# A change to a kernel

A Trainium2 kernel in raw Bass. Each change is traced through the code before it is run; then its result is given, and at the end why.

## The kernel

This version passes the check below. Parts that the changes do not touch are left out, as marked.

~~~python
from contextlib import ExitStack
import concourse.bass as bass
from concourse import mybir
from concourse.alu_op_type import AluOpType as ALU
F32 = mybir.dt.float32
I32 = mybir.dt.int32
BF16 = mybir.dt.bfloat16
ACT = mybir.ActivationFunctionType
AX = mybir.AxisListType
N = 128
C = 32
G, S = 4, 32
NC = N * C
GC = G * C
BANK = 512
# ... lines 16 to 19 left out
E0, K0, H0 = 16, 8, 128
SEG = N // E0
SEGI = N // SEG
SEGT = SEGI * N
E3 = 8
SLOTS = 4
HALF_ROWS = G * C // 2
# ... lines 27 to 34 left out
NCH_N = N // CHUNK
NS_N = NCH_N // STREAMS
STREAM_ORDER = ((0, 1), (1, 0))
ROWCH = N // CHUNK
ROWS_S = ROWCH // STREAMS
GENERAL_ROUNDS = G * NCH - 1
GENERAL_SCANS = ROWCH - 1
EPS, EPS_C = 1e-5, 1e-6
TRIS = ("L0", "L1", "L3")
# ... lines 44 to 50 stand in the diff
SCAN_TOL = 2.0 * FIXED_TOL
PAR = {}
_at = 0
for _name, _count in (
    [(f"{l}_w", 160) for l in ("L0", "L1", "L3")] + [(f"{l}_wo", 32) for l in ("L0", "L1", "L3")]
    + [(f"{l}_{v}", 1) for l in ("L0", "L1", "L3") for v in ("lnw", "lnb", "low", "lob")]
    + [("gate", E0), ("gate_b", 1), ("conv", TAPS * C)]
    + [(f"{l}_{v}", n) for l in ("R1", "R2") for v, n in (("W", C), ("VT", C), ("gamma", 1), ("beta", 1))]
    + [("router", E3), ("expert", E3 * C)]
# ... lines 60 to 65 left out
for _name, _count in ([(f"{l}_b", 160) for l in ("L0", "L1", "L3")] + [(f"{l}_bo", 32) for l in ("L0", "L1", "L3")]
                      + [("router_b", E3), ("expert_b", E3 * C)]):
# ... lines 68 to 70 left out
class Stage:
    def __init__(self, name, src, dst, scratch, eps, e2):
        self.name, self.s, self.at = name, {}, {}
        self.src, self.dst, self.scratch = src, dst, scratch
        self.eps, self.e2 = eps, e2
# ... lines 76 to 80 left out
def build(nc, x_d, par_d, row_d, mask_d, w1_d, w2_d, w2l_d, out_d):
    with ExitStack() as ctx:
        def sb(name, shape, dt=F32):
            return ctx.enter_context(nc.sbuf_tensor(name, shape, dt))
        def sem(name):
            return ctx.enter_context(nc.semaphore(name))
        XR = sb("x_rows", [N, NC])
        XC = sb("x_cols", [N, NC])
        Z = sb("z", [N, NC])
        SQR = sb("squares", [N, NC])
        ZT = sb("z_t", [GC, S, N])
        AB = sb("ab", [N, 2 * NC])
# ... lines 93 to 95 left out
        TMP = sb("tmp", [N, 2, 2 * BANK])
        par = sb("par", [GC, NPAR])
        row = sb("row", [1, NROW])
# ... lines 99 to 101 left out
        ident = sb("ident", [N, N])
        d32 = sb("d32", [N, C])
        d16 = sb("d16", [N, E0])
        e16 = sb("e16", [E0, SEG, E0])
        m4 = sb("m4", [N, G])
        m2 = sb("m2", [N, 2])
# ... lines 108 to 110 left out
        same16 = sb("same16", [N, SEG, E0])
        shift = sb("shift", [N, N])
        eps = sb("eps", [N, 4])
# ... lines 114 to 122 left out
        gate_cent = sb("gate_cent", [GC, E0])
        fold = sb("fold", [GC, GC])
        gw = sb("gw", [GC, 2, N])
        PSUM = ctx.enter_context(nc.psum_tensor("psum", [N, 8 * BANK], F32))
        def bank(b, cols=BANK, n=1):
            return PSUM[:, b * BANK:b * BANK + (n - 1) * BANK + cols]
        def blocks(t):
            return t[:, 0:NC].rearrange("p (g s c) -> p g s c", g=G, s=S)
        def pcol(name, rows=GC):
            a, n = PAR[name]
            return par[0:rows, a:a + n]
# ... lines 134 to 139 left out
        par_in = sem("par_in")
# ... lines 141 to 145 left out
        families = {
            "norm": "moments:8 std:8 rstd:8 centred:8 z:8",
            "scale": "moments:8 std:8 rstd:8 z:8",
            "turn": "zt_ps:8 zt:8",
            "weights": "w_half:4 w_dve:4 w_pe:1",
            "ones": "one:8",
            "tri": "zt_ps:8 zt:8 proj:32 sig:32 gate:32 lin:32 k_ps:8 k_act:4 k_dve:4 kt_ps:8 kt:8"
                   " o_ps:8 o_sq:8 o_sum:8 o_std:8 o_rstd:8 o_rg:8 o_mul:8 xg:8 xb:8 done:8",
            "turn_x": "ps:8 act:4 dve:4",
            "rec": "w_sum:1 w_cent:1 w_half:2 w_dve:1 w_pe:1 wx_ps:8 wx:8 bn:4 bnc:2 bn_ps:3 std1:1 bnw:5 step_ps:56 step_y0:29 step_y1:29 edge_ps:2"
                   " edge:3 chk:4 chk_ps:1 flag:2 y_ps:8 done:8",
        }
        shared = {}
        def stage(name, kinds, own="", src=None, dst=None, scratch=None, eps=0, e2=0.0):
            L = Stage(name, src, dst, scratch, eps, e2)
            for kind in kinds.split():
                if kind not in shared:
                    shared[kind] = [0, {}]
                    for word in families[kind].split():
                        shared[kind][1][word.split(":")[0]] = sem(f"{kind}_{word.split(':')[0]}")
                before, sems = shared[kind]
                shared[kind][0] += 1
                for word in families[kind].split():
                    key, n = word.split(":")
                    L.s[key], L.at[key] = sems[key], before * int(n)
            for key in own.split():
                L.s[key], L.at[key] = sem(f"{name}_{key}"), 0
            return L
# ... lines 174 to 176 left out
        t0 = stage("L0", "norm weights ones tri", "bt_ps bt_act bt_dve", src=XC, scratch=XR, eps=0, e2=EPS)
        f0 = stage("F0", "scale turn", "w_gate w_dve lg_ps lg_act pad best top neg cand_ps cand fin mk_ps mk sel exp esum tot_ps tot w wt_ps"
                   " wt_act wt_dve pool_ps pl plt_ps plt h_ps h o_ps outm_ps outm y_ps done", src=XC, eps=1, e2=0.0)
        t1 = stage("L1", "norm weights ones tri", src=XC, scratch=XR, eps=0, e2=EPS)
        r1 = stage("R1", "scale turn rec", "g_ps g_y0 g_y1 g_edge_ps g_edge g_turned", src=XC, eps=1, e2=0.0)
        v1 = stage("V1", "turn_x", src=XC, dst=XR)
        sc = stage("SC", "norm turn", "pads w_dve w_pool conv row0 row1 kept size chk chk_ps flag g_conv g_row0 g_row1 g_turned"
                   " y_ps done", src=XR, eps=2, e2=0.0)
# ... lines 185 to 191 stand in the diff
        t0.ready = X_LOADED
        f0.ready = x_chunks(t0)
        t1.ready = [[(f0.s["done"], min(2 * (q % 4) + 2 + SEGI * (q // 4), SEGI // 2))] for q in range(Q)]
        r1.ready = x_chunks(t1)
        v1.ready = x_done(r1)
        sc.ready = [turned(v1)] * Q
        v2.ready = x_done(sc)
        r2.ready = [turned(v2)] * Q
        t3.ready = x_chunks(r2)
        f3.ready = x_chunks(t3)
        for L in (t0, t1, t3, f3):
            L.function = ACT.Sigmoid
        f0.function = ACT.Exp
        f0.outputs_of, r1.outputs_of = t0, t1
        t3.banks_free = x_done(r2)
        f3.early_banks_free = [(t3.s["o_mul"], t3.at["o_mul"] + S // 4 - 2)]
        f3.banks_free = [(t3.s["o_mul"], t3.at["o_mul"] + S // 4)]
# ... lines 209 to 212 left out
        def over_c(t):
            return t.unsqueeze(3).to_broadcast([N, SQ, G, C])
# ... lines 215 to 219 left out
        def ln_dve_step(dve, L, u):
            X4 = by_block(L.src) if L is sc else blocks(L.src).rearrange("p g s c -> p s g c")
# ... lines 222 to 232 left out
            if 0 <= before < Q:
                r, c = slice(SQ * before, SQ * u), last_channel(L)
# ... lines 235 to 239 left out
                dve.tensor_tensor(Z4[:, r, :, 0:c], X4[:, r, :, 0:c],
                                  ln_moment(before, 1).unsqueeze(3).to_broadcast([N, SQ, G, c]), ALU.subtract)\
                    .then_inc(L.s["centred"], 1)
        def ln_act_step(act, L, u):
            STD, _ = ln_parts()
            q = u
            if 0 <= q < Q:
                act.wait_ge(L.s["moments"], L.at["moments"] + q + 1)
                act.activation(STD[:, q], ln_moment(q, 2), ACT.Sqrt, bias=eps[:, L.eps:L.eps + 1],
                               scale=(1.0 + L.e2) / C).then_inc(L.s["std"], 1)
                if q == Q - 1 and L.function is not None:
# ... lines 251 to 260 left out
        def ln_pool_step(pool, L, u):
            q = u - 1
            if 0 <= q < Q:
# ... lines 264 to 273 left out
                pool.tensor_tensor(Z4[:, r, :, 0:c], values[:, r, :, 0:c],
                                   RSTD[:, q].unsqueeze(3).to_broadcast([N, SQ, G, c]), ALU.mult).then_inc(L.s["z"], 1)
# ... lines 276 to 293 left out
        def turn_pe(pe, L, b, src, ps="zt_ps", act="zt_act", dve="zt_dve"):
# ... lines 295 to 299 left out
        def turn_copy(eng, L, b, dst, done, ps="zt_ps"):
            eng.wait_ge(L.s[ps], L.at[ps] + b + 1)
            if b % 2:
                eng.tensor_copy(dst, bank(b % 2)).then_inc(L.s[done], 1)
            else:
                eng.activation(dst, bank(b % 2), ACT.Copy).then_inc(L.s[done], 1)
# ... lines 306 to 324 left out
        def consts_pool(pool):
            pool.memset(ident[:, :], 0.0).then_inc(const_pool, 1)
# ... lines 327 to 333 left out
            for k, v in enumerate((EPS_C * EPS, EPS, EPS_C)):
                pool.memset(eps[:, k:k + 1], v).then_inc(const_pool, 1)
# ... lines 336 to 339 left out
        def consts_dve(dve):
            dve.wait_ge(const_pool, POOL_CONSTS)
            i3 = ident[:, :]
            dve.tensor_reduce(d32[:, :], i3.rearrange("p (g c) -> p c g", g=G), AX.X, ALU.add).then_inc(const_dve, 1)
            dve.tensor_reduce(m4[:, :], i3.rearrange("p (g c) -> p g c", g=G), AX.X, ALU.add).then_inc(const_dve, 1)
            dve.tensor_reduce(d16[:, :], i3.rearrange("p (s e) -> p e s", e=E0), AX.X, ALU.add).then_inc(const_dve, 1)
            dve.tensor_reduce(m8[:, :], i3.rearrange("p (s e) -> p s e", e=E0), AX.X, ALU.add).then_inc(const_dve, 1)
# ... lines 347 to 351 left out
            dve.tensor_tensor(cent[:, :], cent[:, :], ident[:, :], ALU.add).then_inc(const_dve, 1)
            dve.tensor_scalar(same32[:, :, :], d32[:, :].unsqueeze(1).to_broadcast(g_c), 1.0 / G, None, ALU.mult)\
                .then_inc(const_dve, 1)
            dve.tensor_copy(same16[:, :, :], d16[:, :].unsqueeze(1).to_broadcast([N, SEG, E0])).then_inc(const_dve, 1)
            dve.tensor_copy(e16[:, :, :], d16[0:E0, :].unsqueeze(1).to_broadcast([E0, SEG, E0])).then_inc(const_dve, 1)
# ... lines 357 to 359 left out
            dve.tensor_tensor(fold[:, :], fold[:, :], ident[:, :], ALU.add).then_inc(const_dve, 1)
            dve.tensor_tensor(m2[:, :], m4[:, 0:2], m4[:, 2:4], ALU.add).then_inc(const_dve, 1)
# ... lines 362 to 371 left out
        def tri_weights1_dve(dve, L):
# ... lines 373 to 378 left out
            dve.tensor_tensor(wotmp[l][:, 0:GC].rearrange("p (g c) -> p g c", g=G),
                              wotmp[l][:, GC:].unsqueeze(1).to_broadcast([GC, G, C]),
                              m4[:, :].unsqueeze(2).to_broadcast([GC, G, C]), ALU.mult).then_inc(sm, 1)
        def tri_weights2_dve(dve, L):
            l, sm = L.name, L.s["w_dve"]
            dve.wait_ge(L.s["w_pe"], L.at["w_pe"] + 1)
            dve.wait_ge(const_dve, DVE_CONSTS)
            dve.tensor_tensor(wp[l][:, :, :], bank(L.wbank)[:, 0:5 * C].unsqueeze(1).to_broadcast([GC, 2, 5 * C]),
                              m2[:, :].unsqueeze(2).to_broadcast([GC, 2, 5 * C]), ALU.mult).then_inc(sm, 1)
# ... lines 388 to 390 left out
            if L is t0:
                dve.tensor_copy(gate_cent[:, :], bank(L.wbank)[:, 320:320 + E0]).then_inc(f0.s["w_gate"], 1)
        def tri_weights_pe(pe, L):
# ... lines 394 to 402 left out
            fold_biases(pe, bank(L.wbank)[:, 0:5 * C], scaled[l][:, :], prow(f"{l}_b"), lnb_at[l][:, :], pcol(f"{l}_w", C))\
                .then_inc(L.s["w_pe"], 1)
        TRI_LN = 5
        KB = [2, 3, 4, 5]
# ... lines 407 to 412 left out
        def tri_pe(pe, L):
            l = L.name
            def project(s):
# ... lines 416 to 418 left out
                for h in range(2):
                    rows = slice(h * HALF_ROWS, (h + 1) * HALF_ROWS)
# ... lines 421 to 424 left out
            for b in range(S // 4):
                turn_z_pe(pe, L, b)
                if b == ahead:
                    pe.wait_ge(L.s["w_dve"], L.at["w_dve"] + TRI_W)
# ... lines 429 to 450 left out
            def out_project(b):
# ... lines 452 to 454 left out
                for k in range(4):
                    for h in range(2):
                        rows = slice(h * HALF_ROWS, (h + 1) * HALF_ROWS)
# ... lines 458 to 474 left out
        def k_copy(eng, L, b):
            eng.wait_ge(L.s["k_ps"], L.at["k_ps"] + b + 1)
            out = Z[:, :].rearrange("p (s g c) -> p c g s", g=G, c=C)[:, 4 * b:4 * b + 4]
            src = bank(KB[b % 4]).rearrange("p (c g s) -> p c g s", c=4, g=G)
            if b % 2:
                eng.tensor_copy(out, src).then_inc(L.s["k_dve"], 1)
            else:
                eng.activation(out, src, ACT.Copy).then_inc(L.s["k_act"], 1)
        def tri_act(act, L, after):
            for s in range(S):
                act.wait_ge(L.s["proj"], L.at["proj"] + s + 1)
                act.activation(GATE[:, s * GC:(s + 1) * GC].rearrange("p (h g c) -> p h g c", h=2, g=2),
                               slot(s)[:, :, :, 4 * C:], ACT.Sigmoid).then_inc(L.s["gate"], 1)
                if s >= SLOTS:
                    act.wait_ge(L.s["lin"], L.at["lin"] + s - SLOTS + 1)
                act.activation(SIG[:, s % SLOTS, :].rearrange("p (h g w) -> p h g w", h=2, g=2),
                               slot(s)[:, :, :, 0:2 * C], ACT.Sigmoid).then_inc(L.s["sig"], 1)
# ... lines 492 to 501 left out
            def out_deviation(b):
                act.wait_ge(L.s["o_sum"], L.at["o_sum"] + b + 1)
                act.activation(stats[:, 0, 16 * b:16 * b + 16], stats[:, 2, 16 * b:16 * b + 16], ACT.Sqrt,
                               bias=eps[:, 1:2], scale=1.0 / C).then_inc(L.s["o_std"], 1)
# ... lines 506 to 536 left out
        def tri_dve(dve, L, after):
# ... lines 538 to 567 left out
            def out_gate(b):
                dve.wait_ge(L.s["o_rg"], L.at["o_rg"] + b + 1)
                if b >= 2:
                    dve.wait_ge(L.s["done"], L.at["done"] + b - 1)
                dve.tensor_tensor(TMP[:, b % 2, 0:BANK].rearrange("p (s h f) -> p h s f", s=4, h=2),
                                  o_bank(b)[:, :, :, 0, :],
                                  GATE[:, b * BANK:(b + 1) * BANK].rearrange("p (s h f) -> p h s f", s=4, h=2), ALU.mult)\
# ... lines 575 to 584 left out
        def tri_pool(pool, L, after):
            X4 = blocks(L.src)
            XB = L.scratch
            pool.wait_ge(L.s["w_dve"], L.at["w_dve"] + TRI_W)
# ... lines 589 to 592 left out
            for t in range(TRI_LN + LN_STEPS if after else S // 4 + 4):
                b = t - 3
                if 0 <= b < S // 4:
                    pool.wait_ge(L.s["o_rstd"], L.at["o_rstd"] + b + 1)
                    g = GATE[:, b * BANK:(b + 1) * BANK].rearrange("p (n c) -> p n c", c=C)
                    pool.tensor_tensor(g, g, stats[:, 3, 16 * b:16 * b + 16].unsqueeze(2).to_broadcast([N, 16, C]),
                                       ALU.mult).then_inc(L.s["o_rg"], 1)
                b = t - 4
                if 0 <= b < S // 4:
                    pool.wait_ge(L.s["o_mul"], L.at["o_mul"] + b + 1)
                    pool.tensor_tensor(X4[:, :, 4 * b:4 * b + 4, :].rearrange("p g s c -> p s g c"),
                                       XB[:, b * BANK:(b + 1) * BANK].rearrange("p (s g c) -> p s g c", s=4, g=G),
                                       TMP[:, b % 2, 0:BANK].rearrange("p (s g c) -> p s g c", s=4, g=G), ALU.add)\
                        .then_inc(L.s["done"], 1)
                if after:
                    ln_pool_step(pool, after, t - TRI_LN)
        def turn_x_pe(pe, V):
            src = V.src[:, :].rearrange("p (n c) -> p c n", c=C)
            wait_all(pe, V.ready)
            for b in range(C // 4):
                if b >= 4:
                    pe.wait_ge(V.s["dve" if b % 2 else "act"], V.at["dve" if b % 2 else "act"] + b // 2 - 1)
                for k in range(4):
                    m = pe.transpose(bank(b % 4)[:, k * N:(k + 1) * N], src[:, 4 * b + k, :], ident[:, :])
                m.then_inc(V.s["ps"], 1)
        def turn_x_copy(eng, V, odd):
            dst = V.dst[:, :].rearrange("p (n c) -> p c n", c=C)
            for b in range(odd, C // 4, 2):
                eng.wait_ge(V.s["ps"], V.at["ps"] + b + 1)
                src = bank(b % 4).rearrange("p (c n) -> p c n", c=4)
                if odd:
                    eng.tensor_copy(dst[:, 4 * b:4 * b + 4, :], src).then_inc(V.s["dve"], 1)
                else:
                    eng.activation(dst[:, 4 * b:4 * b + 4, :], src, ACT.Copy).then_inc(V.s["act"], 1)
        LOG = AB[:, 0:SEGT + K0]
        REPL = AB[:, SEGT + K0:2 * (SEGT + K0)]
        PROB = SQR[:, 0:SEGT]
        WGT = SQR[:, SEGT:2 * SEGT]
        WT = GATE[:, 0:SEGI * N].rearrange("p (i f) -> p i f", i=SEGI)
        PM = TMP[:, 0, 0:SEG * C].rearrange("p (s c) -> p s c", s=SEG)
        best = sb("best", [N, 4 * K0])
        top = sb("top", [N, 6, K0])
# ... lines 635 to 641 stand in the diff
        o2 = sb("o2", [C, SEG, E0])
        outm = sb("outm", [N, SEG, C])
        def f0_weights_dve(dve):
            v = gw[:, :, :].rearrange("p q (b r e) -> p q b r e", b=G, r=2)
            dve.wait_ge(f0.s["w_gate"], f0.at["w_gate"] + 1)
            for q in range(2):
                dve.tensor_tensor(v[:, q, :, q, :], gate_cent[:, :].unsqueeze(1).to_broadcast([GC, G, E0]),
                                  m4[:, :].unsqueeze(2).to_broadcast([GC, G, E0]), ALU.mult).then_inc(f0.s["w_dve"], 1)
        def f0_pe(pe):
            L = f0
            pe.wait_ge(L.s["w_dve"], L.at["w_dve"] + 2)
# ... lines 653 to 663 left out
            pe.wait_ge(L.s["top"], L.at["top"] + 1)
            for s in range(SEG):
                m = pe.matmul(bank(6)[0:E0, s * K0:(s + 1) * K0], ident[:, s * E0:(s + 1) * E0], top[:, 0, :],
# ... lines 667 to 680 left out
            for b in range(SEGI // 4):
# ... lines 682 to 684 left out
                for k in range(4):
                    i = 4 * b + k
                    m = pe.transpose(bank(2 + b % 2)[:, k * N:(k + 1) * N], WGT[:, i * N:(i + 1) * N], ident[:, :])
                m.then_inc(L.s["wt_ps"], 1)
                if b == 1:
                    pe.wait_ge(L.s["esum"], L.at["esum"] + 1)
                    pe.matmul(bank(6)[:, 256:257], same16[:, :, :], small[:, 4:5], start=True, stop=True)\
                        .then_inc(L.s["tot_ps"], 1)
                if b >= 1:
# ... lines 694 to 705 stand in the diff
                m = pe.matmul(bank(6)[0:C, 320 + e:321 + e], w2[:, e, :], hid[:, 1, e:e + 1], start=True, stop=True)
            m.then_inc(L.s["o_ps"], 1)
            pe.wait_ge(L.s["plt"], L.at["plt"] + 2)
            pe.matmul(bank(6)[:, 352:352 + C], o2[:, :, :], ident[0:C, 0:C], start=True, stop=True).then_inc(L.s["outm_ps"], 1)
            pe.wait_ge(L.s["outm"], L.at["outm"] + 1)
            for V, count in ((t1, TRI_W), (t3, TRI_W), (f3, 2), (r1, 1), (r2, 1)):
                pe.wait_ge(V.s["w_dve"], V.at["w_dve"] + count)
            for b in range(SEGI // 2):
                if b >= 4:
                    pe.wait_ge(L.s["done"], L.at["done"] + b - 3)
# ... lines 716 to 720 left out
        def f0_act(act):
            L = f0
            for b in range(4):
                act.wait_ge(L.s["lg_ps"], L.at["lg_ps"] + b + 1)
                act.activation(LOG[:, b * BANK:(b + 1) * BANK], bank(AS_FREED[b]), ACT.Identity, bias=pcol("gate_b"))\
                    .then_inc(L.s["lg_act"], 1)
            act.wait_ge(L.s["neg"], L.at["neg"] + 1)
            act.activation(PROB, LOG[:, 0:SEGT], ACT.Exp, bias=small[:, 0:1], accum_out=small[:, 1:2])\
                .then_inc(L.s["exp"], 1)
            act.wait_ge(L.s["mk"], L.at["mk"] + 2)
            act.activation(small[:, 3:4], small[:, 6:7], ACT.Exp, bias=top[:, 0, 0:1], scale=-1.0)\
                .then_inc(L.s["exp"], 1)
            warm_table(act, ACT.Gelu)
            for b in range(0, SEGI // 4, 2):
# ... lines 735 to 746 stand in the diff
                dve.wait_ge(L.s["lg_act"], L.at["lg_act"] + b + 1)
                dve.max(best[:, b * K0:(b + 1) * K0], LOG[:, b * BANK:(b + 1) * BANK]).then_inc(L.s["best"], 1)
            dve.wait_ge(L.s["best"], L.at["best"] + 4)
# ... lines 750 to 756 stand in the diff
            dve.wait_ge(L.s["cand"], L.at["cand"] + 1)
            dve.max(cand[:, 1, 0:K0], cand[:, 0, 0:nk]).then_inc(L.s["fin"], 1)
            dve.wait_ge(L.s["fin"], L.at["fin"] + 1)
            dve.match_replace(out=cand[:, 2, 0:nk], in_to_replace=cand[:, 1, 0:K0], in_values=cand[:, 0, 0:nk],
                              imm_value=-3.0 * FAR).then_inc(L.s["fin"], 1)
            dve.wait_ge(L.s["fin"], L.at["fin"] + 2)
            dve.tensor_tensor(cand[:, 3, 0:nk], cand[:, 2, 0:nk], cand[:, 0, 0:nk], ALU.not_equal).then_inc(L.s["fin"], 1)
            dve.tensor_copy(cand[:, 3, nk:nk + 1], cand[:, 1, 0:1]).then_inc(L.s["fin"], 1)
            dve.wait_ge(L.s["mk_ps"], L.at["mk_ps"] + 1)
            seg = TMP[:, 1, 0:nk].rearrange("p (s k) -> p s k", s=SEG)
            dve.tensor_tensor(seg, bank(7, nk).rearrange("p (s k) -> p s k", s=SEG),
                              m8[:, :].unsqueeze(2).to_broadcast([N, SEG, K0]), ALU.mult).then_inc(L.s["mk"], 1)
            dve.tensor_copy(small[:, 6:7], bank(7)[:, nk:nk + 1]).then_inc(L.s["mk"], 1)
            dve.wait_ge(L.s["mk"], L.at["mk"] + 1)
            dve.tensor_reduce(top[:, 1, :], seg.rearrange("p s k -> p k s"), AX.X, ALU.add).then_inc(L.s["sel"], 1)
            dve.wait_ge(L.s["sel"], L.at["sel"] + 1)
            dve.tensor_tensor(top[:, 2, :], top[:, 1, :], top[:, 0, :], ALU.mult).then_inc(L.s["sel"], 1)
            dve.tensor_scalar(top[:, 3, :], top[:, 1, :], -1.0, FAR, ALU.add, ALU.mult).then_inc(L.s["sel"], 1)
            dve.wait_ge(L.s["sel"], L.at["sel"] + 3)
            dve.tensor_tensor(top[:, 4, :], top[:, 2, :], top[:, 3, :], ALU.add).then_inc(L.s["sel"], 1)
            dve.wait_ge(L.s["sel"], L.at["sel"] + 4)
            dve.match_replace(out=REPL, in_to_replace=top[:, 4, :], in_values=LOG, imm_value=-3.0 * FAR)\
# ... lines 779 to 781 left out
            for b in range(SEGI // 4):
                cols = slice(b * BANK, (b + 1) * BANK)
                dve.scalar_tensor_tensor(out=WGT[:, cols], in0=REPL[:, cols], scalar=-2.0 * FAR, in1=PROB[:, cols],
                                         op0=ALU.is_lt, op1=ALU.mult).then_inc(L.s["w"], 1)
            dve.wait_ge(L.s["exp"], L.at["exp"] + 2)
            dve.tensor_tensor(small[:, 4:5], small[:, 1:2], small[:, 3:4], ALU.mult).then_inc(L.s["esum"], 1)
            for b in range(1, SEGI // 4, 2):
                dve.wait_ge(L.s["wt_ps"], L.at["wt_ps"] + b + 1)
                dve.tensor_copy(WT[:, 4 * b:4 * b + 4, :], bank(2 + b % 2)).then_inc(L.s["wt_dve"], 1)
                if b == 1:
                    dve.wait_ge(L.s["tot_ps"], L.at["tot_ps"] + 1)
                    dve.reciprocal(small[:, 2:3], bank(6)[:, 256:257]).then_inc(L.s["tot"], 1)
                    dve.wait_ge(L.s["tot"], L.at["tot"] + 1)
                    dve.tensor_tensor(small[:, 5:6], small[:, 2:3], small[:, 3:4], ALU.mult).then_inc(L.s["tot"], 1)
                    later_weights_dve(dve)
            dve.wait_ge(L.s["pool_ps"], L.at["pool_ps"] + 1)
            own = m8[:, :].unsqueeze(2).to_broadcast([N, SEG, C])
            dve.wait_ge(L.s["tot"], L.at["tot"] + 2)
            dve.scalar_tensor_tensor(out=PM, in0=bank(7)[:, 128:128 + SEG * C].rearrange("p (s c) -> p s c", s=SEG),
                                     scalar=small[:, 5:6], in1=own, op0=ALU.mult, op1=ALU.mult)\
                .then_inc(L.s["pl"], 1)
            dve.wait_ge(L.s["pl"], L.at["pl"] + 1)
            dve.tensor_reduce(pool32[:, :], PM.rearrange("p s c -> p c s"), AX.X, ALU.add).then_inc(L.s["pl"], 1)
# ... lines 805 to 814 stand in the diff
            dve.wait_ge(L.s["outm_ps"], L.at["outm_ps"] + 1)
            dve.scalar_tensor_tensor(out=outm[:, :, :], in0=bank(6)[:, 352:352 + C].unsqueeze(1).to_broadcast([N, SEG, C]),
                                     scalar=small[:, 5:6], in1=own, op0=ALU.mult, op1=ALU.mult)\
                .then_inc(L.s["outm"], 1)
            xi = XC[:, :].rearrange("p (s i c) -> p i s c", s=SEG, i=SEGI)
            for b in range(SEGI // 2):
                dve.wait_ge(L.s["y_ps"], L.at["y_ps"] + b + 1)
                for k in range(2):
                    x = xi[:, 2 * b + k]
                    i = dve.tensor_tensor(x, x, bank(2 + b % 4)[:, k * SEG * C:(k + 1) * SEG * C]
                                          .rearrange("p (s c) -> p s c", s=SEG), ALU.add)
                i.then_inc(L.s["done"], 1)
# ... lines 827 to 842 left out
        for L in (r1, r2):
            rec_w[L.name] = {k: sb(f"{L.name}_{k}", [GC, GC]) for k in ("wbd", "wraw", "vt")}
            rec_w[L.name] |= {"wbn": wbn, "wbnt": wbnt}
        def rec_weights1_dve(dve, L):
            W, w = rec_w[L.name], pcol(f"{L.name}_W")
            g_c = [GC, G, C]
            groups = m4[:, :].unsqueeze(2).to_broadcast(g_c)
            dve.tensor_reduce(w_cent[:, 0:1], w, AX.X, ALU.add).then_inc(L.s["w_sum"], 1)
            dve.tensor_tensor(W["vt"][:, :].rearrange("p (g c) -> p g c", g=G),
                              pcol(f"{L.name}_VT").unsqueeze(1).to_broadcast(g_c), groups, ALU.mult).then_inc(L.s["w_half"], 1)
            dve.wait_ge(L.s["w_sum"], L.at["w_sum"] + 1)
            dve.tensor_scalar(w_cent[:, 1:], w, float(C), w_cent[:, 0:1], ALU.mult, ALU.subtract).then_inc(L.s["w_cent"], 1)
            dve.wait_ge(L.s["w_cent"], L.at["w_cent"] + 1)
            dve.scalar_tensor_tensor(out=W["wbd"][:, :].rearrange("p (g c) -> p g c", g=G),
                                     in0=w_cent[:, 1:].unsqueeze(1).to_broadcast(g_c), scalar=1.0 / C, in1=groups,
                                     op0=ALU.mult, op1=ALU.mult).then_inc(L.s["w_half"], 1)
        def rec_weights2_dve(dve, L):
            dve.wait_ge(L.s["w_pe"], L.at["w_pe"] + 1)
            dve.tensor_copy(rec_w[L.name]["wraw"][:, :], bank(L.wbank)[:, L.wcol:L.wcol + GC]).then_inc(L.s["w_dve"], 1)
        def rec_weights_pe(pe, L):
            pe.wait_ge(L.s["w_half"], L.at["w_half"] + 2)
            pe.transpose(bank(L.wbank)[:, L.wcol:L.wcol + GC], rec_w[L.name]["wbd"][:, :], ident[:, :])\
                .then_inc(L.s["w_pe"], 1)
# ... lines 866 to 872 left out
        def rec_pe(pe, L):
            W = rec_w[L.name]
            def turn_y(b):
                for s in range(4 * b, 4 * b + 4):
                    m = pe.transpose(bank(4 + b % 4)[:, s % 4 * N:(s % 4 + 1) * N], Y[:, 1:, s], ident[:, :])
                return m
            pe.wait_ge(L.s["w_dve"], L.at["w_dve"] + 1)
# ... lines 880 to 896 left out
            pe.transpose(bank(6)[:, 0:GC], W["wbn"][:, :], ident[:, :]).then_inc(L.s["bn_ps"], 1)
# ... lines 898 to 917 left out
            pe.transpose(bank(1)[0:1, 0:GC], mv[:, 10:11], ident[:, :]).then_inc(L.s["chk_ps"], 1)
# ... lines 919 to 941 left out
            for b in range(4, S // 4):
                pe.wait_ge(L.s["done"], L.at["done"] + b - 3)
                turn_y(b).then_inc(L.s["y_ps"], 1)
        def rec_act(act, L):
            act.wait_ge(L.s["bnc"], L.at["bnc"] + 1)
            act.activation(mv[:, 6:7], mv[:, 5:6], ACT.Sqrt, bias=eps[:, 1:2]).then_inc(L.s["std1"], 1)
# ... lines 948 to 977 left out
        def rec_dve(dve, L, after):
# ... lines 979 to 986 left out
            dve.tensor_tensor(mv[:, 2:3], mv[:, 0:1], bank(6, 1), ALU.subtract).then_inc(L.s["bn"], 1)
# ... lines 988 to 990 left out
            dve.tensor_tensor(mv[:, 4:5], mv[:, 3:4], mv[:, 1:2], ALU.add).then_inc(L.s["bn"], 1)
# ... lines 992 to 1000 left out
            dve.tensor_tensor(mv[:, 9:10], pcol(f"{L.name}_beta"), mv[:, 11:12], ALU.subtract).then_inc(L.s["bnw"], 1)
# ... lines 1002 to 1011 left out
            dve.tensor_tensor(moved[:, 1:, :], inner, old[:, :, :], ALU.subtract).then_inc(L.s["chk"], 1)
            dve.tensor_tensor(moved[:, 0, 1:], Y[:, N, 0:S - 1], Y[:, 0, 1:], ALU.subtract).then_inc(L.s["chk"], 1)
            dve.wait_ge(L.s["edge_ps"], L.at["edge_ps"] + 2)
            dve.tensor_tensor(moved[:, 0, 0:1], bank(0, 1), Y[:, 0, 0:1], ALU.subtract).then_inc(L.s["chk"], 1)
# ... lines 1016 to 1030 left out
            for b in range(1 + LN_STEPS if after else S // 4):
                if b < S // 4:
                    dve.wait_ge(L.s["y_ps"], L.at["y_ps"] + b + 1)
                    x = X4[:, :, 4 * b:4 * b + 4, :].rearrange("p g s c -> p s g c")
                    dve.tensor_tensor(x, x, bank(4 + b % 4).rearrange("p (s g c) -> p s g c", s=4, g=G), ALU.add)\
                        .then_inc(L.s["done"], 1)
# ... lines 1037 to 1046 left out
        def scan_weights_pool(pool):
            pool.memset(toep[:, :, :, :], 0.0).then_inc(sc.s["w_dve"], 1)
            pool.wait_ge(sc.s["w_dve"], sc.at["w_dve"] + 1)
# ... lines 1050 to 1071 left out
        def scan_pe(pe):
# ... lines 1073 to 1085 left out
            for r, (first, steps, before) in enumerate(ROUNDS):
# ... lines 1087 to 1090 left out
                for k in range(steps):
                    for h in range(STREAMS):
                        pe.wait_ge(L.s[f"row{h}"], L.at[f"row{h}"] + before + k + 1)
                        step(first + k, h).then_inc(L.s["conv"], 1)
# ... lines 1095 to 1101 left out
            pe.matmul(bank(1)[0:1, 0:GC], mv[:, 10:11], ident[:, :], start=False, stop=True).then_inc(L.s["chk_ps"], 1)
# ... lines 1103 to 1120 left out
            for b in range(4, NB // 4):
                pe.wait_ge(L.s["done"], L.at["done"] + b - 3)
                turn_rows(b).then_inc(L.s["y_ps"], 1)
        def scan_dve(dve):
            L = sc
            dve.wait_ge(L.s["zt"], L.at["zt"] + NB // 4)
            def row_step(off, h):
                return dve.scalar_tensor_tensor(
                    out=scan_rows(SCN[:, :, 1:1 + NB], off + 1, h),
                    in0=bank(2 + h, ROWS_S * NB).rearrange("p (k n) -> p k n", n=NB), scalar=0.0,
                    in1=scan_rows(RIN, off, h), op0=ALU.max, op1=ALU.add)
            for h in range(STREAMS):
                dve.wait_ge(L.s[f"row{h}"], L.at[f"row{h}"] + 1)
            for r, (first, steps, before) in enumerate(ROUNDS):
# ... lines 1135 to 1139 left out
                for k in range(steps):
                    for h in range(STREAMS):
                        dve.wait_ge(L.s["conv"], L.at["conv"] + 2 * (before + k) + h + 1)
                        row_step(first + k, h).then_inc(L.s[f"row{h}"], 1)
# ... lines 1144 to 1151 left out
            dve.tensor_tensor(differ.rearrange("p (k n) -> p k n", n=NB), kept, ends, ALU.subtract)\
# ... lines 1153 to 1168 left out
            for b in range(NB // 4):
                dve.wait_ge(L.s["y_ps"], L.at["y_ps"] + b + 1)
                x = XR[:, b * BANK:(b + 1) * BANK]
                dve.tensor_tensor(x, x, bank(4 + b % 4), ALU.add).then_inc(L.s["done"], 1)
        wr = sb("wr", [GC, G, E3])
        we = sb("we", [GC, 2, E3 * C])
        rank = sb("rank", [N, E3], BF16)
        NE = N * E3
        RT = [AB[:, k * NE:(k + 1) * NE].rearrange("p (n e) -> p n e", e=E3) for k in range(8)]
        M1, M2, DIF, W1S, W2S = (SQR[:, k * N:(k + 1) * N] for k in range(5))
        ranks16 = sb("ranks16", [N, 2, N, E3], BF16)
        rmax16 = sb("rmax16", [N, 2, N], BF16)
        RANK1, RANK2, R1M, R2M = ranks16[:, 0], ranks16[:, 1], rmax16[:, 0], rmax16[:, 1]
        EPAIRS = S // 2
# ... lines 1183 to 1189 stand in the diff
                return PSUM[:, 4 * BANK:6 * BANK].rearrange("p (g e c) -> p e g c", g=G, e=E3)
            return PSUM[:, 0:G * BANK].rearrange("p (g f) -> p g f", g=G)[:, :, 0:E3 * C]\
                .rearrange("p g (e c) -> p e g c", e=E3)
        F3_COLS = E3 + E3 * C
        def f3_weights_pool(pool):
            for e in range(E3):
                pool.memset(rank[:, e:e + 1], float(E3 - e)).then_inc(f3.s["rank"], 1)
        def f3_weights_dve(dve):
            L = f3
            dve.wait_ge(L.s["w_pe"], L.at["w_pe"] + 1)
            src = bank(L.wbank)
            dve.tensor_tensor(wr[:, :, :], src[:, 0:E3].unsqueeze(1).to_broadcast([GC, G, E3]),
                              m4[:, :].unsqueeze(2).to_broadcast([GC, G, E3]), ALU.mult).then_inc(L.s["w_dve"], 1)
            dve.tensor_tensor(we[:, :, :], src[:, E3:F3_COLS].unsqueeze(1).to_broadcast([GC, 2, E3 * C]),
                              m2[:, :].unsqueeze(2).to_broadcast([GC, 2, E3 * C]), ALU.mult).then_inc(L.s["w_dve"], 1)
        def f3_weights_pe(pe):
            a, b = PAR["router"][0], ROW["router_b"][0]
            fold_biases(pe, bank(f3.wbank)[:, 0:F3_COLS], par[:, a:a + F3_COLS], row[0:1, b:b + F3_COLS])\
                .then_inc(f3.s["w_pe"], 1)
        def f3_pe(pe):
            L = f3
            pe.wait_ge(L.s["w_dve"], L.at["w_dve"] + 2)
            def route(b):
                pe.wait_ge(L.s["zt"], L.at["zt"] + b + 1)
                for s in range(4 * b, 4 * b + 4):
                    m = pe.matmul(bank(6 + s // 16)[:, s % 16 * G * E3:(s % 16 + 1) * G * E3], ZT[:, s, :], wr[:, :, :],
                                  start=True, stop=True)
                return m
            for b in range(S // 4):
                turn_z_pe(pe, L, b)
                if b == 3:
                    wait_all(pe, L.early_banks_free)
# ... lines 1222 to 1228 stand in the diff
                if s >= 2:
                    pe.wait_ge(L.s["e_mul"], L.at["e_mul"] + s - 1)
                if s % 2:
                    for q in range(2):
                        for h in range(2):
                            rows = slice(h * HALF_ROWS, (h + 1) * HALF_ROWS)
                            m = pe.matmul(bank(4 + h)[:, q * E3 * C:(q + 1) * E3 * C], ZT[rows, s, :], we[rows, q, :],
                                          start=True, stop=True)
                else:
                    for g in range(G):
                        rows = slice(g * C, (g + 1) * C)
                        m = pe.matmul(bank(g, E3 * C), ZT[rows, s, :], we[rows, g % 2, :], start=True, stop=True)
                m.then_inc(L.s["e_ps"], 1)
            def add_up(j):
                pe.wait_ge(L.s["e_half"], L.at["e_half"] + min(2 * j + 2, S - 1))
                if j < EPAIRS - 1:
                    pe.wait_ge(L.s["e_quart"], L.at["e_quart"] + j + 1)
                else:
                    pe.wait_ge(L.s["e_last"], L.at["e_last"] + 2)
                if j == 0:
                    pe.wait_ge(L.s["top"], L.at["top"] + F3_LOGITS_READ)
                if j >= 2:
                    pe.wait_ge(L.s["done"], L.at["done"] + j - 1)
                o = bank(6 + j % 2, 2 * GC)
                pe.matmul(o, ident[:, :], HALVES[:, j % 4, 0, :, :], start=True, stop=False)
                for e in (2, 3):
                    pe.matmul(o[:, 0:GC], ident[:, :], HALVES[:, j % 4, e, 0, :], start=False, stop=False)
                pe.matmul(o, ident[:, :], HALVES[:, j % 4, 1, :, :], start=False, stop=True).then_inc(L.s["e_sum"], 1)
            for j in range(EPAIRS):
                expert(2 * j)
                expert(2 * j + 1)
                if j >= SUM_LAG:
                    add_up(j - SUM_LAG)
            for j in range(EPAIRS - SUM_LAG, EPAIRS):
# ... lines 1263 to 1271 stand in the diff
            sm = L.s["top"]
            def then(ins):
                n[0] += 1
# ... lines 1275 to 1299 stand in the diff
                if s >= 4:
                    dve.wait_ge(L.s["e_half"], L.at["e_half"] + s - 3)
                dve.tensor_tensor(WEIGHED[:, s % 4, :].rearrange("p (e g c) -> p e g c", e=E3, g=G), f3_out(s),
                                  wts[:, s].unsqueeze(3).to_broadcast([N, E3, G, C]), ALU.mult).then_inc(L.s["e_mul"], 1)
            def add_pair(j):
                dve.wait_ge(L.s["e_sum"], L.at["e_sum"] + j + 1)
                dve.tensor_tensor(pair_x(j), pair_x(j), bank(6 + j % 2, 2 * GC).rearrange("p (s g c) -> p s g c", s=2, g=G),
                                  ALU.add).then_inc(L.s["done"], 1)
            for j in range(EPAIRS):
# ... lines 1309 to 1312 left out
            dve.wait_ge(L.s["e_mul"], L.at["e_mul"] + S)
            half_sum(dve, S - 1, "e_last")
            dve.wait_ge(L.s["e_last"], L.at["e_last"] + 1)
            quarter_sum(dve, EPAIRS - 1, "e_last")
            for j in range(EPAIRS - SUM_LAG, EPAIRS):
                add_pair(j)
        def pair_x(j):
            return blocks(XC)[:, :, 2 * j:2 * j + 2, :].rearrange("p g s c -> p s g c")
        def half_sum(eng, s, done="e_half"):
            halves = WEIGHED[:, s % 4, :].rearrange("p (a e f) -> p a e f", a=2, f=GC)
            eng.tensor_tensor(HALVES[:, s // 2 % 4, :, s % 2, :], halves[:, 0], halves[:, 1], ALU.add)\
                .then_inc(f3.s[done], 1)
        def quarter_sum(eng, j, done="e_quart"):
            halves = HALVES[:, j % 4, :, 1, :]
# ... lines 1327 to 1334 stand in the diff
                    pool.wait_ge(L.s["e_sum"], L.at["e_sum"] + s // 2 - 3)
                half_sum(pool, s)
                if s % 2:
                    pool.wait_ge(L.s["e_half"], L.at["e_half"] + s + 1)
                    quarter_sum(pool, s // 2)
        for L, b, col in ((t0, 2, 0), (t1, 0, 0), (t3, 1, 0), (f3, 4, 0), (r1, 5, 0), (r2, 5, GC)):
            L.wbank, L.wcol = b, col
        def later_weights_pe(pe):
# ... lines 1343 to 1353 left out
        @block.sync
        def _(sp):
            XC4, D4 = blocks(XC), x_d.rearrange("(g s) j c -> j g s c", g=G)
            for q in range(LOADS):
                if q == 1:
                    sp.dma_start(par[:, :], par_d).then_inc(par_first, 16)
                    sp.dma_start(row[:, :], row_d).then_inc(par_first, 16)
                r = slice(q * S // LOADS, (q + 1) * S // LOADS)
# ... lines 1362 to 1368 stand in the diff
            for b in range(S // 4):
                sp.wait_ge(f3.s["done"], f3.at["done"] + 2 * b + 2)
                for g in range(G):
                    sp.dma_start(out4[:, g, 4 * b:4 * b + 4, :], XC4[:, g, 4 * b:4 * b + 4, :]).then_inc(out_stored, 16)
            sp.wait_ge(out_stored, 16 * G * (S // 4))
        @block.gpsimd
        def _(pool):
            consts_pool(pool)
# ... lines 1377 to 1379 left out
            tri_pool(pool, t0, f0)
# ... lines 1381 to 1389 left out
            tri_pool(pool, t3, f3)
            f3_pool(pool)
        @block.scalar
        def _(act):
            ln_act(act, t0)
            tri_act(act, t0, f0)
# ... lines 1396 to 1405 left out
            tri_act(act, t3, f3)
            f3_act(act)
        @block.vector
        def _(dve):
# ... lines 1410 to 1417 left out
            tri_dve(dve, t0, f0)
# ... lines 1419 to 1427 left out
            tri_dve(dve, t3, f3)
# ... lines 1429 to 1443 left out
def packed(inputs, np):
    def col(a, rows=N):
# ... lines 1446 to 1449 left out
    L0, L1, L3, F0, F3 = "L0_conv_", "L1_conv_", "L3_conv_", "L0_ffn_", "L3_ffn_"
# ... lines 1451 to 1464 left out
    rows = [i[L0 + n] for n in ("bga", "bgb", "bla", "blb", "bgo")]
# ... lines 1466 to 1468 left out
    row = np.concatenate([np.asarray(r) for r in rows])[None, :]
# ... lines 1470 to 1492 left out
~~~

## The check

Each version is built for the chip and then run in the instruction-level simulator with its race detector on. The run must end, and the outputs must be finite and agree with the reference within bounds. A version can fail by a data race, a semaphore race, a deadlock, NaN or inf, wrong values, a read of memory that it has not written, or a refusal by the build. The simulator fills memory that was never written with NaN and refuses most reads of bytes that still belong to an earlier tile. The race detector takes semaphore waits and drains, with what follows from them, as order. Queue order serves between TensorE's matmuls and transposes, except in the row-tile case below; on another engine it does not order a compute instruction's write after an earlier compute instruction's read, whatever the distance. It also counts as data races, when nothing orders them, two engines on one PSUM bank and 32-partition quadrant, reads included; two matmuls from different row tiles of one tiling mode into one bank and quadrant; and two Pool instructions in which different Q7 cores both read or both write the same 16 partitions, the cores being counted from each operand's start partition. A wait on an engine's compute instruction covers its earlier compute instructions. Most reads of SBUF or PSUM bytes last written under another tensor's name are refused, padding included.

## Change 1, to the kernel above

~~~diff
--- before.py
+++ after.py
@@ -44,7 +44,7 @@
 POOL_CONSTS = 11
 DVE_CONSTS = 12
 PAR_FIRST = 16 * 2
-PAR_LOADS = 16 * 4
+PAR_LOADS = 16 * 8
 SCAN_COPIES = 36
 FAR = 1.0e30
 FIXED_TOL = 2.0 ** -22
@@ -185,7 +185,7 @@
         v2 = stage("V2", "turn_x", src=XR, dst=XC)
         r2 = stage("R2", "scale turn rec", "g_ps g_y0 g_y1 g_edge_ps g_edge g_turned", src=XC, eps=1, e2=0.0)
         t3 = stage("L3", "norm weights ones tri", src=XC, scratch=XR, eps=0, e2=EPS)
-        f3 = stage("F3", "norm ones turn", "w_dve w_pe rank hot rt_ps top diff sg e_ps e_mul e_half e_last e_quart e_sum done", src=XC, eps=1, e2=0.0)
+        f3 = stage("F3", "norm ones turn", "w_dve w_pe rank rt_ps top diff sg e_ps e_mul e_half e_last e_quart e_sum done", src=XC, eps=1, e2=0.0)
         x_done = lambda L: [(L.s["done"], L.at["done"] + S // 4)]
         x_chunks = lambda L: [[(L.s["done"], L.at["done"] + q + 1)] for q in range(Q)]
         turned = lambda L: [(L.s["act"], L.at["act"] + 4), (L.s["dve"], L.at["dve"] + 4)]
@@ -635,7 +635,10 @@
         cand = sb("cand", [E0, 4, SEG * K0 + 1])
         small = sb("small", [N, 16])
         pool32 = sb("pool32", [N, C])
-        w1 = sb("w1", [C + 1, E0, H0])
+        pooled = sb("pooled", [N, G, C])
+        HID = PSUM[:, 0:G * BANK].rearrange("p (g f) -> p g f", g=G)[:, :, 0:E0 // G]
+        w1 = sb("w1", [G * C, E0 // G, H0])
+        b1 = sb("b1", [E0, H0])
         w2 = sb("w2", [H0, E0, C])
         w2l = sb("w2l", [C, E0])
         hid = sb("hid", [N, 2, E0])
@@ -694,12 +697,15 @@
                     pool_rows(b - 1)
             pool_rows(SEGI // 4 - 1).then_inc(L.s["pool_ps"], 1)
             pe.wait_ge(L.s["pl"], L.at["pl"] + 4)
-            pe.matmul(bank(6)[0:C, 264:264 + E0], pool32[:, :], d16[:, :], start=True, stop=True).then_inc(L.s["plt_ps"], 1)
+            pe.matmul(bank(6)[:, 264:264 + E0], pooled[:, :, :], d16[:, :], start=True, stop=True).then_inc(L.s["plt_ps"], 1)
+            pe.wait_ge(par_in, PAR_LOADS)
+            for g in range(G):
+                pe.matmul(HID[:, g, :], b1[:, :], ident[0:E0, g * E0 // G:(g + 1) * E0 // G], start=True, stop=False)
             pe.wait_ge(L.s["plt"], L.at["plt"] + 1)
-            pe.wait_ge(L.s["pad"], L.at["pad"] + 2)
-            pe.wait_ge(par_in, PAR_LOADS)
-            for e in range(E0):
-                m = pe.matmul(bank(6)[:, 288 + e:289 + e], w1[:, e, :], hid[0:C + 1, 0, e:e + 1], start=True, stop=True)
+            for k in range(E0 // G):
+                for g in range(G):
+                    rows, e = slice(g * C, (g + 1) * C), g * E0 // G + k
+                    m = pe.matmul(HID[:, g, k:k + 1], w1[rows, k, :], hid[rows, 0, e:e + 1], start=False, stop=True)
             m.then_inc(L.s["h_ps"], 1)
             pe.wait_ge(L.s["h"], L.at["h"] + 1)
             for e in range(E0):
@@ -735,12 +741,10 @@
                 act.wait_ge(L.s["wt_ps"], L.at["wt_ps"] + b + 1)
                 act.activation(WT[:, 4 * b:4 * b + 4, :], bank(2 + b % 2), ACT.Copy).then_inc(L.s["wt_act"], 1)
             act.wait_ge(L.s["h_ps"], L.at["h_ps"] + 1)
-            act.activation(hid[:, 1, :], bank(6)[:, 288:288 + E0], ACT.Gelu).then_inc(L.s["h"], 1)
+            act.activation(hid[:, 1, :].rearrange("p (g k) -> p g k", g=G), HID, ACT.Gelu).then_inc(L.s["h"], 1)
         def f0_pool(pool):
             pool.memset(LOG[:, SEGT:], -FAR).then_inc(f0.s["pad"], 1)
             pool.wait_ge(f0.s["pad"], 1)
-            pool.memset(hid[C:C + 1, 0, :], 1.0).then_inc(f0.s["pad"], 1)
-            pool.wait_ge(f0.s["pad"], 2)
         def f0_dve(dve):
             L = f0
             for b in range(4):
@@ -750,7 +754,7 @@
             dve.max(top[:, 0, :], best[:, :]).then_inc(L.s["top"], 1)
             dve.wait_ge(L.s["top"], L.at["top"] + 1)
             dve.tensor_scalar(small[:, 0:1], top[:, 0, 0:1], -1.0, None, ALU.mult).then_inc(L.s["neg"], 1)
-            dve.wait_ge(L.s["pad"], L.at["pad"] + 2)
+            dve.wait_ge(L.s["pad"], L.at["pad"] + 1)
             dve.wait_ge(L.s["cand_ps"], L.at["cand_ps"] + 1)
             nk = SEG * K0
             dve.tensor_copy(cand[:, 0, 0:nk], bank(6)[0:E0, 0:nk]).then_inc(L.s["cand"], 1)
@@ -805,10 +809,10 @@
             dve.wait_ge(L.s["pl"], L.at["pl"] + 2)
             dve.tensor_reduce(small[:, 7:8], pool32[:, :], AX.X, ALU.add).then_inc(L.s["pl"], 1)
             dve.wait_ge(L.s["pl"], L.at["pl"] + 3)
-            dve.tensor_scalar(pool32[:, :], pool32[:, :], float(C), small[:, 7:8], ALU.mult, ALU.subtract)\
-                .then_inc(L.s["pl"], 1)
+            dve.tensor_scalar(pooled[:, :, :], pool32[:, :].unsqueeze(1).to_broadcast([N, G, C]), float(C), small[:, 7:8],
+                              ALU.mult, ALU.subtract).then_inc(L.s["pl"], 1)
             dve.wait_ge(L.s["plt_ps"], L.at["plt_ps"] + 1)
-            dve.tensor_scalar(hid[0:C, 0, :], bank(6)[0:C, 264:264 + E0], 1.0 / C, None, ALU.mult).then_inc(L.s["plt"], 1)
+            dve.tensor_scalar(hid[:, 0, :], bank(6)[:, 264:264 + E0], 1.0 / C, None, ALU.mult).then_inc(L.s["plt"], 1)
             dve.wait_ge(L.s["o_ps"], L.at["o_ps"] + 1)
             dve.tensor_tensor(o2[:, :, :], bank(6)[0:C, 320:320 + E0].unsqueeze(1).to_broadcast([C, SEG, E0]),
                               w2l[:, :].unsqueeze(1).to_broadcast([C, SEG, E0]), ALU.add).then_inc(L.s["plt"], 1)
@@ -1183,7 +1187,7 @@
         SUM_LAG = 2
         WEIGHED = GATE[:, :].rearrange("p (k f) -> p k f", k=4)
         HALVES = Z[:, :].rearrange("p (j e k f) -> p j e k f", j=4, e=E3 // 2, k=2)
-        F3_LOGITS_READ = 6
+        F3_LOGITS_READ = 20
         LOGITS = bank(6, n=2).rearrange("p (n e) -> p n e", e=E3)
         def f3_out(s):
             if s % 2:
@@ -1222,7 +1226,9 @@
                     for a in range(b - 1):
                         route(a)
                 if b >= 3:
-                    route(b - 1)
+                    m = route(b - 1)
+                    if b == S // 8:
+                        m.then_inc(L.s["rt_ps"], 1)
             wait_all(pe, L.banks_free)
             route(7).then_inc(L.s["rt_ps"], 1)
             def expert(s):
@@ -1263,9 +1269,11 @@
                 add_up(j)
         def f3_act(act):
             L = f3
-            act.wait_ge(L.s["diff"], L.at["diff"] + 1)
-            act.activation(W1S, DIF, ACT.Sigmoid).then_inc(L.s["sg"], 1)
-            act.activation(W2S, DIF, ACT.Sigmoid, scale=-1.0).then_inc(L.s["sg"], 1)
+            for h in range(2):
+                n = slice(h * N // 2, (h + 1) * N // 2)
+                act.wait_ge(L.s["diff"], L.at["diff"] + h + 1)
+                act.activation(W1S[:, n], DIF[:, n], ACT.Sigmoid).then_inc(L.s["sg"], 1)
+                act.activation(W2S[:, n], DIF[:, n], ACT.Sigmoid, scale=-1.0).then_inc(L.s["sg"], 1)
         def f3_dve(dve):
             L = f3
             n = [0]
@@ -1275,25 +1283,30 @@
                 ins.then_inc(sm, 1)
                 dve.wait_ge(sm, n[0])
             def per_e(t):
-                return t.unsqueeze(2).to_broadcast([N, N, E3])
-            ranks = rank[:, :].unsqueeze(1).to_broadcast([N, N, E3])
+                return t.unsqueeze(2).to_broadcast([N, N // 2, E3])
+            ranks = rank[:, :].unsqueeze(1).to_broadcast([N, N // 2, E3])
             dve.wait_ge(L.s["rank"], L.at["rank"] + E3)
-            dve.wait_ge(L.s["rt_ps"], L.at["rt_ps"] + 1)
-            def choose(logits, m, rm, hot, r, second=False):
+            def choose(logits, m, rm, hot, r, dif=None):
                 then(dve.tensor_reduce(m, logits, AX.X, ALU.max))
-                if second:
-                    dve.tensor_tensor(DIF, M1, M2, ALU.subtract).then_inc(L.s["diff"], 1)
+                if dif is not None:
+                    dve.tensor_tensor(dif[0], dif[1], m, ALU.subtract).then_inc(L.s["diff"], 1)
                 then(dve.tensor_tensor(r, logits, per_e(m), ALU.is_equal))
                 then(dve.tensor_tensor(r, r, ranks, ALU.mult))
                 then(dve.tensor_reduce(rm, r, AX.X, ALU.max))
                 then(dve.tensor_tensor(hot, r, per_e(rm), ALU.is_equal))
-            choose(LOGITS, M1, R1M, RT[1], RANK1)
-            then(dve.scalar_tensor_tensor(out=RT[2], in0=RT[1], scalar=-FAR, in1=LOGITS, op0=ALU.mult, op1=ALU.add))
-            choose(RT[2], M2, R2M, RT[3], RANK2, second=True)
-            dve.wait_ge(L.s["sg"], L.at["sg"] + 2)
-            then(dve.tensor_tensor(RT[3], RT[3], per_e(W2S), ALU.mult))
-            dve.wait_ge(L.s["hot"], L.at["hot"] + 1)
-            then(dve.tensor_tensor(RT[4], RT[5], RT[3], ALU.add))
+            for h in range(2):
+                tokens = slice(h * N // 2, (h + 1) * N // 2)
+                m1, m2, dif, w1s, w2s = (t[:, tokens] for t in (M1, M2, DIF, W1S, W2S))
+                first, rest, second, both = (RT[k][:, tokens, :] for k in (1, 2, 3, 4))
+                dve.wait_ge(L.s["rt_ps"], L.at["rt_ps"] + h + 1)
+                choose(LOGITS[:, tokens, :], m1, R1M[:, tokens], first, RANK1[:, tokens, :])
+                then(dve.scalar_tensor_tensor(out=rest, in0=first, scalar=-FAR, in1=LOGITS[:, tokens, :], op0=ALU.mult,
+                                              op1=ALU.add))
+                choose(rest, m2, R2M[:, tokens], second, RANK2[:, tokens, :], (dif, m1))
+                dve.wait_ge(L.s["sg"], L.at["sg"] + 2 * h + 2)
+                then(dve.tensor_tensor(first, first, per_e(w1s), ALU.mult))
+                then(dve.tensor_tensor(second, second, per_e(w2s), ALU.mult))
+                then(dve.tensor_tensor(both, first, second, ALU.add))
             wts = RT[4].rearrange("p (s g) e -> p s e g", g=G)
             def weigh(s):
                 dve.wait_ge(L.s["e_ps"], L.at["e_ps"] + s + 1)
@@ -1327,8 +1340,6 @@
             eng.tensor_tensor(halves[:, 0:2], halves[:, 0:2], halves[:, 2:4], ALU.add).then_inc(f3.s[done], 1)
         def f3_pool(pool):
             L = f3
-            pool.wait_ge(L.s["sg"], L.at["sg"] + 1)
-            pool.tensor_tensor(RT[5], RT[1], W1S.unsqueeze(2).to_broadcast([N, N, E3]), ALU.mult).then_inc(L.s["hot"], 1)
             for s in range(S - 1):
                 pool.wait_ge(L.s["e_mul"], L.at["e_mul"] + s + 1)
                 if s >= 8:
@@ -1362,7 +1373,9 @@
                 for g in range(G):
                     sp.dma_start(XC4[:, g, r, :], D4[:, g, r, :]).then_inc(x_in[q], 16)
             sp.dma_start(mask[:, :], mask_d).then_inc(par_in, 16)
-            sp.dma_start(w1[:, :, :], w1_d).then_inc(par_in, 16)
+            for g in range(G):
+                sp.dma_start(w1[g * C:(g + 1) * C, :, :], w1_d[0:C, g * E0 // G:(g + 1) * E0 // G, :]).then_inc(par_in, 16)
+            sp.dma_start(b1[:, :], w1_d[C, :, :]).then_inc(par_in, 16)
             sp.dma_start(w2[:, :, :], w2_d).then_inc(par_in, 16)
             sp.dma_start(w2l[:, :], w2l_d).then_inc(par_in, 16)
             out4 = out_d.rearrange("(g s) j c -> j g s c", g=G)
~~~

### Trace

1. The hunks in order.
 - PAR_LOADS goes from 64 to 128.
 - F3 loses semaphore `hot`.
 - New `pooled` [128,4,32] and `b1` [16,128]. `w1` becomes [128,4,128]. `HID` is a view of PSUM banks 0 to 3, columns 0 to 3 of each.
 - f0_pe: the plt matmul now has 128 output partitions. Four bias matmuls go into HID, then 16 row-tiled w1 matmuls with start=False.
 - f0_act: Gelu reads HID instead of bank 6.
 - f0_pool: the ones row and its `pad` increment go. f0_dve waits for pad+1.
 - f0_dve writes `pooled` instead of pool32 in place, and hid[:,0,:] on all partitions.
 - F3_LOGITS_READ goes from 6 to 20. f3_pe increments rt_ps twice. f3_act and f3_dve run in two token halves. f3_pool loses the RT[5] product.
 - sync: w1 by four DMAs, plus b1.

2. Loads. On par_in: mask 1, w1 4, b1 1, w2 1, w2l 1, so 8 × 16 = 128 = PAR_LOADS. For g=1 the source is `w1_d[0:C, 4:8, :]` and the destination is w1[32:64], shape [32,4,128] on both sides. b1 receives `w1_d[C, :, :]`, [16,128]. PE waits `par_in, PAR_LOADS` before b1 and w1 are read. All 128 partitions of w1 are written. Closed.

3. Removed pad. The only printed increment left is the LOG memset, value 1; DVE waits for +1 and PE's wait for +2 is deleted. The row hid[32] formerly held ones; now DVE writes hid[0:128,0,0:16] before the w1 matmuls read any of it. No printed wait asks for 2 any longer.

4. pooled and plt. `pl` counts: PM 1, pool32 2, small[:,7:8] 3, pooled 4. PE waits pl+4. lhsT pooled is [128, 128 columns], rhs d16 is [128,16], output bank 6 columns 264:280, with each group g holding the same 32 channels. DVE then scales to hid[:,0,:] and increments plt to 1. start=True clears bits of bank 6, but its earlier column 256 was read by the reciprocal before pl+4, and data are not cleared anyway. Sound.

5. Arithmetic of HID. The bias for g=2 is b1ᵀ · ident[0:16, 8:12], which puts bias of expert 8+k in HID[:,2,k]. The w1 matmul for k=1, g=2 has rows 64:96, e=9, and weights w1[64:96,1,:] = expert 9. It lands at HID[:,2,1] with start=False. The bias matmul had start=True on that bank, and set the bits of columns 0 to 3, so the sum accumulates. ACT reads [128,4,4] into hid[:,1,:] as (g k), the order e=4g+k. In queue order the values are right.

6. Are banks 0 to 3 free at the bias matmuls? Banks 2 and 3 held the WT transposes; their odd copies are on DVE before pl, and the even ACT copies feed pool_rows, whose waits are left out. Banks 0 and 1 are also t1 and t3 weight banks, read in `later_weights_dve`, which DVE runs before pl 4. Its body is partly left out, so nothing is claimed about it beyond that. Afterwards the y matmuls into banks 2 to 5 wait for outm, which follows o_ps, h and so the Gelu read.

7. Row tiles. Question: do matmuls of different row tiles meet in one bank? Among the 16 w1 matmuls, group g sits on rows 32g to 32g+31 and writes bank g only: tile 0 to bank 0, tile 32 to bank 1, and so on. Those are apart.
 The bias matmuls differ. `pe.matmul(HID[:, g, :], b1[:, :], ident[0:E0, ...])` contracts over partitions 0 to 15, so each of the four runs in row tile 0 with a 32-row tile, whatever g is. Bank 1 is therefore written by row tile 0 (bias g=1) and by row tile 32 (w1 rows 32:64); bank 2 by tiles 0 and 64; bank 3 by tiles 0 and 96. Both kinds have 128 output columns and a 32-row strip: one tiling mode. All four quadrants of the bank are covered by both.

8. Does anything order the two? After the bias loop the only wait is `pe.wait_ge(L.s["plt"], L.at["plt"] + 1)`. That increment comes from the DVE scale, which waited for plt_ps, and plt_ps is raised by the plt matmul, issued before the bias matmuls. So the wait covers the plt matmul and what preceded it, and none of the bias matmuls. They carry no then_inc at all. The par_in wait stands before the bias loop and concerns DMAs.
 Queue order remains. The Trainium skill's PSUM page says that different row tiles may not access one PSUM bank at the same time and that software must synchronise them; the check likewise excepts row tiles from TensorE queue order. First trip: bias g=3 into bank 3 from tile 0, then k=0, g=0 (tile 0, bank 0, same tile, ordered), then k=0, g=1: tile 32 into bank 1, unordered with bias g=1 from tile 0. This pair stays open.

9. Could the K of 16 put the bias in another mode, say full 128 rows? The TensorE page describes tiles of 32 rows located by the operands' start partition; 16 rows fit the smallest. The builder's choice is not printed, so some doubt remains, but the smallest strip is the natural reading.

10. F3 routing. b=3 runs route 0, 1, 2; b=4 runs route(3) with rt_ps 1, since S//8=4. That completes s=0 to 15, all of bank 6, tokens 0 to 63. Routes 4 to 7 fill bank 7; route(7) raises rt_ps to 2. DVE's first half reads bank 6 only while PE writes bank 7: different banks.

11. F3 counts. One half of `top` is 5 + 1 + 5 + 3 = 14. In the second half the logits are read by instructions 15, 16 and 20, so 20 covers the last read before add_up(0) overwrites bank 6. diff reaches 1 and 2; sg reaches 2 and 4; DVE waits 2h+2. ACT's W1S half and DVE's halves of DIF never overlap. The in-place `first` products follow waits through `then`.

12. Removed `hot`: its pool producer and its DVE wait both go. Pool then begins with e_mul+1, which follows DVE's wts. RT[4] is written by DVE itself, with a wait. SBUF shrinks in w1 by 6 KiB against about 1 KiB added.

13. Weighing: values, counts and F3 check out on the printed lines. The open pair is the bias matmuls in row tile 0 against w1 matmuls in row tiles 32, 64 and 96, in banks 1 to 3, with no semaphore between. The forecast is a data race reported there; the remaining chance lies in the builder placing the 16-row matmul in another tiling mode.

Verdict before the run: it fails with a data race (chance of passing: 17 in 100).

### Result

The version failed with a data race.

~~~text
PsumBankConflict: PSUM bank conflict (core 0): PE WRITE(psum) and the earlier PE WRITE(psum) both use PSUM bank 1, partitions 0-31, and nothing orders them: the earlier instruction is PE instruction #364 and engine PE is only synchronized with PE instructions through #362. PSUM collision: two Tensor Engine matmuls from different row tiles (stationary operands at SBUF partitions 0 and 32, tiling mode 32x128) write the same PSUM bank quadrant (partitions 0-127 and 0-127) without ordering. The PE array runs different row tiles of one tiling mode concurrently; on trn2 this is NRT error 1004 (PSUM_COLLISION) at 4 or more fp32 columns per matmul and silently wrong sums at 1-2 columns.
Prior Instruction I-4642 :  PE Matmult out=[dt.float32@psum_set+512:[[4096, 128], [1, 4]]] in=[dt.float32@ident_set+4:[[128, 16], [1, 4]], dt.float32@b1_set:[[128, 16], [1, 128]]] start_tensor_calc=True stop_tensor_calc=False tile_size=(32, 128) tile_position=(0, 0) 
Current Instruction I-4647 :  PE Matmult out=[dt.float32@psum_set+512:[[4096, 128], [1, 1]]] in=[dt.float32@hid_set+1028:[[32, 32], [1, 1]], dt.float32@w1_set+16384:[[512, 32], [1, 128]]] start_tensor_calc=False stop_tensor_calc=True tile_size=(32, 128) tile_position=(32, 0) 
~~~

## Trying a fix

Steps 7 and 8 found it: PE #364, the tile-0 bias matmul into bank 1, meets the w1 matmul from partition 32, while PE is synchronized only through #362. The repair puts the bias loop before the `plt_ps` matmul, so the existing `plt` wait covers all four banks.

~~~diff
--- before.py
+++ after.py
@@ -698,8 +698,8 @@
             pool_rows(SEGI // 4 - 1).then_inc(L.s["pool_ps"], 1)
             pe.wait_ge(L.s["pl"], L.at["pl"] + 4)
-            pe.matmul(bank(6)[:, 264:264 + E0], pooled[:, :, :], d16[:, :], start=True, stop=True).then_inc(L.s["plt_ps"], 1)
             pe.wait_ge(par_in, PAR_LOADS)
             for g in range(G):
                 pe.matmul(HID[:, g, :], b1[:, :], ident[0:E0, g * E0 // G:(g + 1) * E0 // G], start=True, stop=False)
+            pe.matmul(bank(6)[:, 264:264 + E0], pooled[:, :, :], d16[:, :], start=True, stop=True).then_inc(L.s["plt_ps"], 1)
             pe.wait_ge(L.s["plt"], L.at["plt"] + 1)
             for k in range(E0 // G):
~~~

The plt matmul now follows the four bias matmuls, DVE waits for its increment, and PE waits for DVE's `plt` before any w1 matmul. That chain orders both row tiles in banks 1 to 3. No count or space changes, and the loads do not depend on PE. The main risk is a fault that this one hid, in the halved F3 routing, where the first half may start while left-out normalisation reads still stand unordered. Chance of passing: 80 in 100.

The patched version stopped with an error in the simulator.

~~~text
RuntimeError: I-4650: start=False matmul into psum outside an open accumulation group in that PSUM bank (none started, already stopped, or the data belongs to another group): missing start=True?
~~~

### A second try, on top of the first

The `PsumBankConflict` no longer shows, and a second fault in the same matmuls does. Each bias matmul opens a group over four columns of bank `g`. The w1 loop runs `k` outside and `g` inside, and every call has `stop=True`. From I-4647, which was `k=0, g=1`, the numbering puts I-4650 at `k=1, g=0`: bank 0 was opened once by its bias and closed by `k=0, g=0`, so the next `start=False` there finds the group already stopped. The `stop=True` written on all 16 calls set this off. A repair can keep each bank's group open through `k=2` and close it at `k=3`. A `start=True` per expert would instead drop the bias, so the stop flag is the place. No other printed matmul of the change has this slip.

~~~diff
--- before.py
+++ after.py
@@ -706,5 +706,6 @@
                 for g in range(G):
                     rows, e = slice(g * C, (g + 1) * C), g * E0 // G + k
-                    m = pe.matmul(HID[:, g, k:k + 1], w1[rows, k, :], hid[rows, 0, e:e + 1], start=False, stop=True)
+                    m = pe.matmul(HID[:, g, k:k + 1], w1[rows, k, :], hid[rows, 0, e:e + 1], start=False,
+                                  stop=k == E0 // G - 1)
             m.then_inc(L.s["h_ps"], 1)
             pe.wait_ge(L.s["h"], L.at["h"] + 1)
~~~

Each of banks 0 to 3 now has one group: bias with `start=True`, three open w1 matmuls, and a stop at `k=3`, before `h_ps` releases the Gelu. No wait or count changes. The closing matmul names only column 3, which passes if groups are kept per bank, as the message words it. The halved F3 routing has not yet been reached, and a fault could still show there. Chance of passing: 77 in 100.

The patched version passed the check.

The run confirms both patches together in the simulator; the patched version was not run on a chip. The reorder cures the race but gives up an overlap: the bias matmuls can no longer run while DVE scales into `hid`, and the plt matmul now waits for `par_in` too. The stop change satisfies the group check; on trn2 `last_mm` has no observable effect. The split of `w1` and the halved F3 routing stay, neither tested alone.

## Why change 1 failed

The deciding rule is in the Trainium skill's PSUM page and in the message: different row tiles may not access one bank at once, and software must synchronise them. Before the change every w1 matmul read `w1[:, e, :]` and `hid[0:C + 1, 0, e:e + 1]`. All started at partition 0 and carried the bias as one more row, so no second row tile entered the bank.

The second fault lay in the same calls. In each of these four banks, written on all 128 partitions, the simulator keeps one accumulation group: `start=True` opens it, `stop=True` closes it, and a later `start=False` is refused. The old calls each had both flags true, so none relied on a group left open. The change kept `stop=True` on four matmuls of one group. On trn2 the same page measured no effect of the stop flag, so that fault is one of the simulator's rules and not of the sums.

To the race a chip would be exposed: the PSUM page measured error 1004 or wrong sums. This pair of 4 and 1 columns was not run there.

The trace in hindsight. Steps 7 and 8 decided the race, and both hold. Step 9's doubt about the tiling mode is settled by tile_size=(32, 128) on both instructions. Step 5 followed the start flags and the written-bits but not `stop=True`, which closes the bank's group at `k=0`; its values hold for the chip's bits, while the simulator refuses the chain. Step 6 left pool_rows' waits open because those lines are left out; the passing run of the patched version, which uses the same banks, reports no fault there.

To carry over. When matmuls into one PSUM bank and quadrant take operands from different start partitions with fewer than 128 contraction rows, work out each matmul's row tile. Queue order does not keep two row tiles of one tiling mode apart there; check for one shared row tile, or for a semaphore wait that covers the earlier matmul or an explicit drain between them. Then follow both flags through the loop order: one start on a group's first matmul and, for the simulator, a stop on its last matmul only.
